# A change to a kernel

A Trainium2 kernel in raw Bass. Each change is traced through the code before it is run; then its result is given, and at the end why.

## The inputs

From the reference program:

~~~python
kernel_name = 'mk_prb_d1_jaxref_r8_4991f8'
~~~

The reference program's inputs, by name, type and shape:

~~~text
L0_attn_x: float32 [4, 512, 128]
L0_attn_A_log: float32 [64]
L0_attn_WB: float32 [64, 128]
L0_attn_bB: float32 [64]
L0_attn_WC: float32 [64, 128]
L0_attn_bC: float32 [64]
L0_attn_Wd: float32 [1, 128]
L0_attn_bd: float32 [1]
L0_attn_Wo: float32 [128, 64]
L0_attn_bo: float32 [128]
L0_ffn_input_ids: int32 [2, 64]
L0_ffn_gate_w: float32 [16, 128]
L0_ffn_gate_b: float32 [16]
L0_ffn_w13: float32 [16, 128, 128]
L0_ffn_w2: float32 [16, 128, 64]
L0_ffn_w13_s: float32 [128, 128]
L0_ffn_w2_s: float32 [128, 64]
~~~

## The kernel

This version passes the check below. Parts that the changes do not touch are left out, as marked.

~~~python
from contextlib import ExitStack
import numpy as np
import concourse.bass as bass
from concourse import mybir
F32 = mybir.dt.float32
F32R = mybir.dt.float32r
BF16 = mybir.dt.bfloat16
ALU = mybir.AluOpType
ACT = mybir.ActivationFunctionType
AX_X = mybir.AxisListType.X
P = 128
BATCH, SEQ, D = 4, 512, 128
STATES = 64
EXPERTS, INTER, TOPK = 16, 64, 4
ROUTE_SCALE = 2.5
ATTN_EPS, LN_EPS = 1e-6, 1e-5
TILE = SEQ
TILES = BATCH
SUB = TILE // P
BLOCKS = TILES * SUB
PAIRS = EXPERTS // 2
STEPS = PAIRS + 1
GROUPS = BATCH // 2
ROUTE = EXPERTS + 2
PARTS = 3
ROW = EXPERTS + 1
KSEL = PARTS * ROW
TAKEN = -3.0e38
FILLER = -2.0e38
WIDE = EXPERTS + 8 - TOPK
C_ROUTE = 0
C_UP = C_ROUTE + ROUTE
C_SHARED = C_UP + PAIRS * 256
C_B = C_SHARED + 256
C_DOWN = C_B + 256
C_TAIL = C_DOWN + PAIRS * 128
C_END = C_TAIL + 256
LOADS = [(0, C_UP + 256), (C_UP + 256, C_UP + 4 * 256), (C_UP + 4 * 256, C_DOWN), (C_DOWN, C_END)]
PIECES = [(0, C_UP + 256)] + [(C_UP + 256 * e, C_UP + 256 * (e + 1)) for e in range(1, PAIRS)] + [
    (C_SHARED, C_DOWN), (C_DOWN, C_DOWN + 512), (C_DOWN + 512, C_TAIL), (C_TAIL, C_END)]
V_ALOG, V_BB, V_BO, V_BD, V_GB = 0, 1, 2, 3, 4
V_END = V_GB + EXPERTS
SELECTORS = PAIRS + 2
SILU_BUFS = 3
V_BUFS = 18
H_BUFS = 3
SPLIT_BUFS = 4
TAILS = [((1, 6), 0), ((2, 3), 1), ((3, 1), 2), ((3, 5), 3)]
LEAD = 2
def piece_of(column):
    return next(n for n, (a, b) in enumerate(PIECES) if a <= column < b)
def load_of(piece):
    return next(n for n, (a, b) in enumerate(LOADS) if a <= PIECES[piece][0] < b)
DOWNS = [(b, e) for b in range(TILES) for e in range(PAIRS)]
for after, b in TAILS:
    DOWNS.insert(DOWNS.index(after) + 1, (b, PAIRS))
LAST_OF = [max(p for p, (tile, _) in enumerate(DOWNS) if tile == b) for b in range(TILES)]
FIRST_OF = [min(p for p, (tile, _) in enumerate(DOWNS) if tile == b) for b in range(TILES)]
START = """
stats0 split0 norm0 stats1 turn0 split1 norm1 up0 split2 stats2 turn1 up1 norm2 split3 up2 stats3 turn2 split4 up3
norm3 split5 up4 turn3 logits0 logits1 up5 split6 logits2 split7 up6 logits3 up7 consts0 split8 route0 up8 route1
up9 route2 split9 up10 route3 up11 route4 split10 up12 route5 up13 route6 split11 up14 route7 up15 soft0 route8 up16 soft1 route9
up17 soft2 route10 spread0"""
ATTENTION = ["delta0 delta1 decay0 bproj0 bproj1 attn0", "attn1 attn2", "attn3 attn4", "attn5 attn6", "attn7", "attn8",
             "attn10 attn11", "attn12 attn13", "attn14 attn15", "attn16", "attn17", "attn18"]
def make_plan():
    plan = [(x.rstrip("0123456789"), int(x[len(x.rstrip("0123456789")):])) for x in START.split()]
    attention = [x.split() for x in ATTENTION]
    down, cast = 0, 0
    total = TILES * STEPS
    first_up = 1 + max(n for what, n in plan if what == "up")
    for j in range(first_up, total + 1):
        if j < total:
            plan.append(("up", j))
        if attention:
            plan += [(x.rstrip("0123456789"), int(x[len(x.rstrip("0123456789")):])) for x in attention.pop(0)]
        upto = (j - first_up + 1) * total // (total - first_up) if j < total else total
        while down < upto:
            while cast < min(total, down + 1 + LEAD) and (DOWNS[cast][0] * STEPS + DOWNS[cast][1] < j or j == total):
                plan.append(("cast", cast))
                cast += 1
            if down == cast:
                break
            plan.append(("down", down))
            if down in LAST_OF:
                plan.append(("out", LAST_OF.index(down)))
            down += 1
    assert not attention
    assert down == total
    for b in range(TILES):
        assert plan.index(("attn", 10 * (b // 2) + 8)) < plan.index(("cast", DOWNS.index((b, PAIRS))))
    ahead = 0
    for what, n in plan:
        ahead += what == "up" and n % STEPS < PAIRS
        ahead -= what == "cast" and DOWNS[n][1] < PAIRS
        assert ahead <= V_BUFS
    return plan
def build(nc, x_rows, x_cols, weights, vectors, sel, ident, out):
    plan = make_plan()
    with ExitStack() as ctx:
        def sb(name, shape, dt=F32):
            return ctx.enter_context(nc.sbuf_tensor(name, shape, dt))
        def sem(name):
            return ctx.enter_context(nc.semaphore(name))
        xr = sb("xr", [P, BLOCKS, D])
        xt = sb("xt", [P, BATCH * SEQ])
        w = sb("w", [P, C_END])
        wh = sb("wh", [P, C_END], F32R)
        wl = sb("wl", [P, C_END], F32R)
        vec = sb("vec", [P, V_END])
        sels = sb("sels", [KSEL, SELECTORS, P], BF16)
        idf = sb("idf", [P, P])
# ... lines 113 to 120 left out
        xh = sb("xh", [P, BATCH * SEQ], F32R)
        xl = sb("xl", [P, BATCH * SEQ], F32R)
# ... lines 123 to 132 left out
        a_neg = sb("a_neg", [P, 1])
        a_eps = sb("a_eps", [P, 1])
        a_rec = sb("a_rec", [P, 1])
        bb_rec = sb("bb_rec", [P, 1])
        lexp = sb("lexp", [P, BLOCKS, EXPERTS])
        lexp1 = sb("lexp1", [P, BLOCKS, EXPERTS])
        scores = sb("scores", [P, BLOCKS, EXPERTS])
        biased = sb("biased", [P, BLOCKS, WIDE])
        top8 = sb("top8", [P, BLOCKS, 8])
# ... lines 142 to 156 left out
        tail = sb("tail", [P, TILES, TILE])
        sels_in = tail[0:KSEL, 0:3, :].rearrange("k t n -> k (t n)")[:, 0:SELECTORS * P].rearrange(
            "k (s n) -> k s n", s=SELECTORS)
        ones = sb("ones", [P, TILE])
        zeros = sb("zeros", [P, TILE])
        da = sb("da", [P, GROUPS, TILE])
        ct = sb("ct", [P, GROUPS, TILE + 1])
        ct_eps = sb("ct_eps", [P, GROUPS, TILE])
        ct_rec = sb("ct_rec", [P, GROUPS, TILE])
        bs = sb("bs", [P, GROUPS, TILE])
        db = sb("db", [P, GROUPS, TILE])
        z, s, state = ct_eps, da, bs
        y = sb("y", [P, 2, TILE])
        def bank(name):
            return ctx.enter_context(nc.psum_tensor(name, [P, TILE], F32))
        gate_ps = [bank("gate0"), bank("gate1")]
        up_ps = [bank("up0"), bank("up1")]
        cast_ps = bank("cast")
        y_ps = [bank("y0"), bank("y1")]
        misc_ps = bank("misc")
        turn_ps = [y_ps[0], y_ps[1], cast_ps, y_ps[0]]
        logits = misc_ps[:, 0:BLOCKS * ROUTE].rearrange("p (q r) -> p q r", r=ROUTE)
        spread_ps = [y_ps[1], misc_ps]
        pair_ps = [y_ps[1], misc_ps]
        consts_done = sem("consts_done")
        x_in = [sem(f"x_in{b}") for b in range(TILES)]
        w_in = [sem(f"w_in{n}") for n in range(len(LOADS))]
        const_in = sem("const_in")
        xt_in = sem("xt_in")
# ... lines 186 to 193 left out
        xl_done = sem("xl_done")
        wh_done = sem("wh_done")
        wl_done = sem("wl_done")
        logits_done = sem("logits_done")
        zb_done = sem("zb_done")
        exp_done = sem("exp_done")
# ... lines 200 to 202 left out
        routed_done = sem("routed_done")
        a_done = sem("a_done")
        spread_done = sem("spread_done")
        routed_t_done = sem("routed_t_done")
        delta_done = sem("delta_done")
        da_done = sem("da_done")
        b_done = sem("b_done")
        bs_done = sem("bs_done")
        ct_done = sem("ct_done")
        ct_eps_done = sem("ct_eps_done")
        db_done = sem("db_done")
        rec_done = sem("rec_done")
# ... lines 215 to 217 left out
        attn_done = sem("attn_done")
# ... lines 219 to 224 left out
        hl_done = sem("hl_done")
        down_done = sem("down_done")
        y_done = sem("y_done")
        y_out = [sem("y_out0"), sem("y_out1")]
        block = ctx.enter_context(nc.Block())
        def position(i):
            return DOWNS.index(divmod(i, PAIRS))
        def cols(b):
            return slice(b * TILE, (b + 1) * TILE)
        def shared_half(b):
            return slice(64, 128) if b % 2 == 0 else slice(0, 64)
        def attn_half(b):
            return slice(0, 64) if b % 2 == 0 else slice(64, 128)
        @block.sync
        def _(sp):
            sp.dma_start(xr[:, 0:SUB, :], x_rows[:, 0:SUB, :]).then_inc(x_in[0], 16)
            for b in range(1, TILES):
                sp.dma_start(xr[:, b * SUB:(b + 1) * SUB, :],
                             x_rows[:, b * SUB:(b + 1) * SUB, :]).then_inc(x_in[b], 16)
                if b == 1:
                    sp.dma_start(vec[:], vectors).then_inc(const_in, 16)
                    sp.dma_start(sels_in, sel).then_inc(const_in, 16)
            sp.dma_start(xt[:], x_cols).then_inc(xt_in, 16)
            for b in range(TILES):
                sp.wait_ge(y_done, b + 1)
                sp.dma_start(out[:, cols(b)], y[:, b % 2, :]).then_inc(y_out[b % 2], 16)
            for n in range(2):
                sp.wait_ge(y_out[n], 16 * TILES // 2)
        @block.gpsimd
        def _(pool):
            steps = [0]
            def link(ins):
                steps[0] += 1
                ins.then_inc(pool_step, 1)
                pool.wait_ge(pool_step, steps[0])
            pool.memset(minus_half[:], -0.5).then_inc(filled, 1)
            pool.memset(ones[:], 1.0).then_inc(filled, 1)
            pool.memset(zeros[:], 0.0).then_inc(filled, 1)
            pool.memset(ct[:, :, 0:1], 1.0).then_inc(filled, 1)
            pool.memset(biased[:, :, EXPERTS:WIDE], FILLER).then_inc(filled, 1)
            pool.wait_ge(filled, 5)
            for what, n in plan:
                if what == "stats":
                    q = slice(n * SUB, (n + 1) * SUB)
                    pool.wait_ge(var_done, n + 1)
                    pool.tensor_tensor(rstd[:, q], var_eps[:, q], minus_half[:], ALU.pow).then_inc(rstd_done, 1)
                if what == "split":
                    a, b = PIECES[n]
                    pool.wait_ge(wh_done, n + 1)
                    pool.tensor_tensor(wl[:, a:b], w[:, a:b], wh[:, a:b].bitcast(F32),
                                       ALU.subtract).then_inc(wl_done, 1)
                if what == "attn" and n % 10 == 1:
                    g = n // 10
                    pool.wait_ge(ct_done, g + 1)
                    pool.tensor_scalar(ct_eps[:, g, :], ct[:, g, 0:TILE], ATTN_EPS, 1.0, ALU.add,
                                       ALU.mult).then_inc(ct_eps_done, 1)
                if what == "attn" and n % 10 == 6:
                    g = n // 10
                    pool.wait_ge(rec_done, 4 * (g + 1))
                    pool.wait_ge(db_done, g + 1)
                    pool.tensor_tensor(z[:, g, :], db[:, g, :], ct_rec[:, g, :], ALU.mult).then_inc(z_done, 1)
                if what == "attn" and n % 10 == 7:
                    g = n // 10
                    pool.wait_ge(s_done, g + 1)
                    pool.tensor_tensor(state[:, g, :], ct[:, g, 0:TILE], s[:, g, :],
                                       ALU.mult).then_inc(state_done, 1)
                if what == "cast":
                    b, e = DOWNS[n]
                    pool.wait_ge(hh_done, n + 1)
                    if n >= SPLIT_BUFS:
                        pool.wait_ge(down_done, n - SPLIT_BUFS + 1)
                    src = h[:, (b * PAIRS + e) % H_BUFS, :] if e < PAIRS else tail[:, b, :]
                    pool.tensor_tensor(hl[:, n % SPLIT_BUFS, :], src, hh[:, n % SPLIT_BUFS, :].bitcast(F32),
                                       ALU.subtract).then_inc(hl_done, 1)
        @block.scalar
        def _(act):
            steps = [0]
            def link(ins):
                steps[0] += 1
                ins.then_inc(act_step, 1)
                act.wait_ge(act_step, steps[0])
            for n, (a, b) in enumerate(LOADS):
                act.dma_start(w[:, a:b], weights[:, a:b]).then_inc(w_in[n], 16)
                if n == 0:
                    act.dma_start(idf[:], ident).then_inc(const_in, 16)
            act.preload_act_table_set("silu_and_others")
            for what, n in plan:
                if what == "norm" and n > 0:
                    act.wait_ge(shift_done, n)
                    for q in range(n * SUB, (n + 1) * SUB):
                        last = act.activation(xr[:, q, :], xr[:, q, :], ACT.Identity, bias=shift[:, q:q + 1],
                                              scale=rstd[:, q:q + 1])
                    last.then_inc(norm_act, 1)
                if what == "split":
                    a, b = PIECES[n]
                    act.wait_ge(w_in[load_of(n)], 16)
                    act.activation(wh[:, a:b], w[:, a:b], ACT.Copy).then_inc(wh_done, 1)
                if what == "consts":
                    act.wait_ge(const_in, 48)
                    act.activation(sels[:], sels_in, ACT.Copy).then_inc(consts_done, 1)
                    act.activation(idb[:], idf[:], ACT.Copy).then_inc(consts_done, 1)
                if what == "turn":
                    act.wait_ge(turned, n + 1)
                    act.activation(xh[:, cols(n)], turn_ps[n][:], ACT.Copy).then_inc(xh_done, 1)
                if what == "route" and n == 0:
                    act.preload_act_table_set("natural_log_exp_and_others")
                    act.wait_ge(zb_done, 1)
                    act.activation(lexp[:], logits[:, :, 0:EXPERTS], ACT.Exp, scale=-1.0).then_inc(exp_done, 1)
                    link(act.activation(zabs[:], zb[:], ACT.Abs))
                    link(act.activation(zexp[:], zabs[:], ACT.Exp, scale=-1.0))
                    act.activation(zln[:], zexp[:], ACT.Ln, bias=1.0).then_inc(exp_done, 1)
                    act.preload_act_table_set("silu_and_others")
                if what == "spread":
                    for m in range(2):
                        act.wait_ge(spread_done, m + 1)
                        act.activation(routed_t[:, 2 * m * TILE:(2 * m + 2) * TILE],
                                       spread_ps[m][:].bitcast(BF16)[0:KSEL, :], ACT.Copy).then_inc(routed_t_done, 1)
                if what == "decay":
                    act.preload_act_table_set("natural_log_exp_and_others")
                    act.wait_ge(a_done, 1)
                    for g in range(GROUPS):
                        act.wait_ge(delta_done, g + 1)
                        act.activation(da[:, g, :], pair_ps[g][:], ACT.Exp, scale=a_neg[:, 0:1]).then_inc(da_done, 1)
                    act.preload_act_table_set("silu_and_others")
                if what == "bproj":
                    act.wait_ge(b_done, n + 1)
                    act.activation(bs[:, n, :], pair_ps[n][:], ACT.Identity, bias=bb_rec[:, 0:1],
                                   scale=a_rec[:, 0:1]).then_inc(bs_done, 1)
                if what == "up":
                    b, e = divmod(n, STEPS)
                    act.wait_ge(up_done, n + 1)
                    if n >= SILU_BUFS:
                        act.wait_ge(v_done, n - SILU_BUFS + 1)
                    if e < PAIRS:
                        act.activation(silu[:, n % SILU_BUFS, :], gate_ps[n % 2][:], ACT.Silu).then_inc(silu_done, 1)
                    else:
                        act.activation(silu[shared_half(b), n % SILU_BUFS, :], gate_ps[n % 2][attn_half(b), :],
                                       ACT.Silu).then_inc(silu_done, 1)
                if what == "cast":
# ... lines 364 to 366 left out
                    else:
                        act.wait_ge(v_done, b * STEPS + STEPS)
                        act.wait_ge(attn_done, b + 1)
                    if n >= SPLIT_BUFS:
                        act.wait_ge(down_done, n - SPLIT_BUFS + 1)
                    src = h[:, (b * PAIRS + e) % H_BUFS, :] if e < PAIRS else tail[:, b, :]
                    act.activation(hh[:, n % SPLIT_BUFS, :], src, ACT.Copy).then_inc(hh_done, 1)
        @block.vector
        def _(dve):
            steps = [0]
            def link(ins):
                steps[0] += 1
                ins.then_inc(dve_step, 1)
                dve.wait_ge(dve_step, steps[0])
            for what, n in plan:
                if what == "stats":
                    dve.wait_ge(x_in[n], 16)
                    qs = range(n * SUB, (n + 1) * SUB)
                    for q in qs:
# ... lines 386 to 394 left out
                if what == "norm" and n == 0:
                    dve.wait_ge(rstd_done, 1)
                    dve.wait_ge(var_done, 1)
                    for q in range(SUB):
                        last = dve.tensor_scalar(xr[:, q, :], xr[:, q, :], neg_mean[:, q:q + 1],
                                                 rstd[:, q:q + 1], ALU.add, ALU.mult)
                    last.then_inc(norm_done, 1)
                if what == "norm" and n > 0:
                    q = slice(n * SUB, (n + 1) * SUB)
                    dve.wait_ge(rstd_done, n + 1)
                    dve.tensor_tensor(shift[:, q], neg_mean[:, q], rstd[:, q], ALU.mult).then_inc(shift_done, 1)
                if what == "turn":
                    dve.wait_ge(xh_done, n + 1)
                    dve.tensor_tensor(xl[:, cols(n)], turn_ps[n][:], xh[:, cols(n)].bitcast(F32),
                                      ALU.subtract).then_inc(xl_done, 1)
                if what == "route" and n == 0:
                    dve.wait_ge(const_in, 48)
                    dve.wait_ge(logits_done, TILES)
                    dve.wait_ge(filled, 5)
                    dve.tensor_copy(zb[:, BLOCKS:BLOCKS + 1], vec[:, V_ALOG:V_ALOG + 1])
                    dve.tensor_scalar(zb[:, 0:BLOCKS], logits[:, :, EXPERTS], vec[:, V_BD:V_BD + 1], None,
                                      ALU.add).then_inc(zb_done, 1)
                if what == "route" and n == 1:
                    dve.wait_ge(exp_done, 1)
                    link(dve.tensor_scalar(lexp1[:], lexp[:], 1.0, None, ALU.add))
                if what == "route" and n in (1, 2):
# ... lines 421 to 445 left out
                if what == "soft" and n == 0:
                    dve.wait_ge(exp_done, 2)
                    link(dve.tensor_scalar(zexp1[:], zexp[:], 1.0, None, ALU.add))
                    link(dve.scalar_tensor_tensor(out=zlost[:], in0=zexp1[:], scalar=1.0, in1=zexp[:],
# ... lines 450 to 452 left out
                if what == "soft" and n == 1:
                    link(dve.tensor_tensor(zlog1p[:], zln[:], zfix[:], ALU.subtract))
                    link(dve.scalar_tensor_tensor(out=softplus[:], in0=zb[:], scalar=0.0, in1=zlog1p[:], op0=ALU.max,
                                                  op1=ALU.add))
                    link(dve.tensor_copy(routed[:, :, EXPERTS], softplus[:, 0:BLOCKS]))
                if what == "soft" and n == 2:
                    link(dve.tensor_scalar(a_neg[:], softplus[:, BLOCKS:BLOCKS + 1], -1.0, None, ALU.mult))
                    link(dve.tensor_scalar(a_eps[:], a_neg[:], ATTN_EPS, None, ALU.add))
                    link(dve.reciprocal(a_rec[:], a_eps[:]))
                    dve.tensor_tensor(bb_rec[:], vec[:, V_BB:V_BB + 1], a_rec[:], ALU.mult).then_inc(a_done, 1)
                if what == "route" and n == 9:
                    link(dve.tensor_copy(routed16[:, :, 0, :], routed[:]))
                    link(dve.tensor_tensor(rest1[:], routed[:], routed16[:, :, 0, :], ALU.subtract))
                    link(dve.tensor_copy(routed16[:, :, 1, :], rest1[:]))
                if what == "route" and n == 10:
                    link(dve.tensor_tensor(rest2[:], rest1[:], routed16[:, :, 1, :], ALU.subtract))
                    dve.tensor_copy(routed16[:, :, 2, :], rest2[:]).then_inc(routed_done, 1)
                if what == "attn":
                    g, part = divmod(n, 10)
                    if part == 0:
                        dve.wait_ge(da_done, g + 1)
                        dve.tensor_tensor_scan(ct[:, g, 1:TILE + 1], da[:, g, :], zeros[:], 1.0, ALU.mult,
                                               ALU.add).then_inc(ct_done, 1)
                    if part == 1:
                        dve.wait_ge(bs_done, g + 1)
                        dve.scalar_tensor_tensor(out=db[:, g, :], in0=da[:, g, :], scalar=1.0, in1=bs[:, g, :],
                                                 op0=ALU.subtract, op1=ALU.mult).then_inc(db_done, 1)
                    if 2 <= part < 6:
                        c = slice((part - 2) * P, (part - 1) * P)
                        dve.wait_ge(ct_eps_done, g + 1)
                        dve.reciprocal(ct_rec[:, g, c], ct_eps[:, g, c]).then_inc(rec_done, 1)
                    if part == 7:
                        dve.wait_ge(z_done, g + 1)
                        dve.tensor_tensor_scan(s[:, g, :], ones[:], z[:, g, :], 0.0, ALU.mult,
                                               ALU.add).then_inc(s_done, 1)
                    if part == 8:
                        dve.wait_ge(state_done, g + 1)
                        for b in (2 * g, 2 * g + 1):
                            half = attn_half(b)
                            dve.wait_ge(consts_done, 1)
                            dve.tensor_tensor(tail[half, b, :], ct[half, g, 0:TILE], state[half, g, :],
                                              ALU.mult).then_inc(attn_done, 1)
                if what == "up":
                    b, e = divmod(n, STEPS)
                    dve.wait_ge(silu_done, n + 1)
                    if e < PAIRS:
                        dve.tensor_tensor(v[:, (b * PAIRS + e) % V_BUFS, :], silu[:, n % SILU_BUFS, :],
                                          up_ps[n % 2][:], ALU.mult).then_inc(v_done, 1)
                    else:
                        half = shared_half(b)
                        dve.wait_ge(consts_done, 1)
                        dve.tensor_tensor(tail[half, b, :], silu[half, n % SILU_BUFS, :], gate_ps[n % 2][half, :],
                                          ALU.mult).then_inc(v_done, 1)
                if what == "cast" and DOWNS[n][1] < PAIRS:
                    b, e = DOWNS[n]
# ... lines 508 to 512 left out
                    dve.tensor_tensor(h[:, i % H_BUFS, :], v[:, i % V_BUFS, :], cast_ps[:],
                                      ALU.mult).then_inc(h_done, 1)
                if what == "out":
                    dve.wait_ge(down_done, LAST_OF[n] + 1)
                    dve.wait_ge(xt_in, 16)
                    if n >= 2:
                        dve.wait_ge(y_out[n % 2], 16 * (n // 2))
                    dve.scalar_tensor_tensor(out=y[:, n % 2, :], in0=y_ps[n % 2][:], scalar=vec[:, V_BO:V_BO + 1],
                                             in1=xt[:, cols(n)], op0=ALU.add, op1=ALU.add).then_inc(y_done, 1)
        @block.tensor
        def _(pe):
            def product(dst, column, width, moving, first=True, last=True, lo_moving=None):
                h_, l_ = wh[:, column:column + width], wl[:, column:column + width]
                pe.matmul(dst, h_, moving, start=first, stop=False)
                pe.matmul(dst, l_, moving, start=False, stop=False)
                return pe.matmul(dst, h_, lo_moving, start=False, stop=last)
            for what, n in plan:
                if what == "turn":
                    if n == 0:
                        pe.wait_ge(const_in, 48)
                        pe.wait_ge(norm_done, 1)
                    else:
                        pe.wait_ge(norm_act, n)
                    if n == 3:
                        pe.wait_ge(xl_done, 1)
                    for q in range(SUB):
                        last = pe.transpose(turn_ps[n][:, q * P:(q + 1) * P], xr[:, n * SUB + q, :], idf[:])
                    last.then_inc(turned, 1)
                if what == "logits":
                    pe.wait_ge(xl_done, n + 1)
                    pe.wait_ge(wl_done, 1)
                    r = slice(C_ROUTE, C_ROUTE + ROUTE)
                    for q in range(n * SUB, (n + 1) * SUB):
                        t = slice(q * P, (q + 1) * P)
                        pe.matmul(logits[:, q, :], xh[:, t], wh[:, r], start=True, stop=False)
                        pe.matmul(logits[:, q, :], xl[:, t], wh[:, r], start=False, stop=False)
                        last = pe.matmul(logits[:, q, :], xh[:, t], wl[:, r], start=False, stop=True)
                    last.then_inc(logits_done, 1)
                if what == "spread":
                    pe.wait_ge(consts_done, 2)
                    pe.wait_ge(routed_done, 1)
                    pe.wait_ge(xl_done, 2)
                    for m in range(2):
                        for q in range(BLOCKS // 2):
                            last = pe.transpose(spread_ps[m][:].bitcast(BF16)[0:KSEL, q * P:(q + 1) * P],
                                                routed16[:, m * BLOCKS // 2 + q, :, :].rearrange("p a r -> p (a r)"),
                                                idb[:])
                        last.then_inc(spread_done, 1)
                if what == "delta":
                    pe.wait_ge(routed_t_done, 2)
                    pe.matmul(pair_ps[n][:], sels[:, PAIRS, :], routed_t[:, cols(2 * n)], start=True, stop=False)
                    pe.matmul(pair_ps[n][:], sels[:, PAIRS + 1, :], routed_t[:, cols(2 * n + 1)], start=False,
                              stop=True).then_inc(delta_done, 1)
                if what == "bproj":
                    pe.wait_ge(da_done, n + 1)
                    pe.wait_ge(wl_done, piece_of(C_B) + 1)
                    for m in range(2):
                        c = cols(2 * n + m)
                        last = product(pair_ps[n][:], C_B + m * P, P, xh[:, c], first=m == 0, last=m == 1,
                                       lo_moving=xl[:, c])
                    last.then_inc(b_done, 1)
                if what == "up":
                    b, e = divmod(n, STEPS)
                    c = cols(b)
                    pe.wait_ge(xl_done, b + 1)
                    if n >= 2:
                        pe.wait_ge(v_done, n - 1)
                    if e < PAIRS:
                        pe.wait_ge(wl_done, piece_of(C_UP + 256 * e) + 1)
                        product(gate_ps[n % 2][:], C_UP + 256 * e, P, xh[:, c], lo_moving=xl[:, c])
                        last = product(up_ps[n % 2][:], C_UP + 256 * e + P, P, xh[:, c], lo_moving=xl[:, c])
                    else:
                        pe.wait_ge(wl_done, piece_of(C_SHARED) + 1)
                        last = product(gate_ps[n % 2][:], C_SHARED + (b % 2) * P, P, xh[:, c], lo_moving=xl[:, c])
                    last.then_inc(up_done, 1)
                if what == "cast" and DOWNS[n][1] < PAIRS:
                    b, e = DOWNS[n]
                    i = b * PAIRS + e
                    pe.wait_ge(routed_t_done, 2)
                    pe.wait_ge(xl_done, 3)
                    if i:
                        pe.wait_ge(h_done, i)
                    pe.matmul(cast_ps[:], sels[:, e, :], routed_t[:, cols(b)], start=True,
                              stop=True).then_inc(cast_done, 1)
                if what == "down":
                    b, e = DOWNS[n]
                    pe.wait_ge(hl_done, n + 1)
                    if e == 0:
                        pe.wait_ge(wl_done, len(PIECES))
                        if b == 0:
                            pe.wait_ge(xl_done, 4)
                        if b == 1:
                            pe.wait_ge(bs_done, 1)
                        if b >= 2:
                            pe.wait_ge(y_done, b - 1)
                    column = C_DOWN + P * e if e < PAIRS else C_TAIL + P * (b % 2)
                    product(y_ps[b % 2][:], column, P, hh[:, n % SPLIT_BUFS, :], first=n == FIRST_OF[b], last=n == LAST_OF[b],
                            lo_moving=hl[:, n % SPLIT_BUFS, :]).then_inc(down_done, 1)
def layouts(a):
    zero = np.zeros((P, STATES), np.float32)
    x = a["L0_attn_x"].reshape(BATCH * SEQ, D)
    w13, w2 = a["L0_ffn_w13"], a["L0_ffn_w2"]
    gate_up = w13.reshape(PAIRS, 2, 2, INTER, D).transpose(4, 0, 2, 1, 3).reshape(D, PAIRS * 256)
    down = w2.reshape(PAIRS, 2, D, INTER).transpose(1, 3, 0, 2).reshape(P, PAIRS * D)
    gate_s, up_s = a["L0_ffn_w13_s"][:INTER].T, a["L0_ffn_w13_s"][INTER:].T
    wb, wo, w2_s, wd = a["L0_attn_WB"].T, a["L0_attn_Wo"].T, a["L0_ffn_w2_s"].T, a["L0_attn_Wd"].T
    weights = np.concatenate([
        a["L0_ffn_gate_w"].T, wd, wd, gate_up, gate_s, up_s, up_s, gate_s, wb, zero, zero, wb, down,
        np.concatenate([wo, w2_s]), np.concatenate([w2_s, wo])], axis=1)
    vectors = np.concatenate([
        np.tile(a["L0_attn_A_log"], 2)[:, None], np.tile(a["L0_attn_bB"], 2)[:, None], a["L0_attn_bo"][:, None],
        np.tile(a["L0_attn_bd"], P)[:, None], np.tile(a["L0_ffn_gate_b"][None, :], (P, 1))], axis=1)
    sel = np.zeros((KSEL, SELECTORS, P), np.float32)
    for part in range(PARTS):
        for e in range(EXPERTS):
            sel[part * ROW + e, e // 2, (e % 2) * INTER:(e % 2 + 1) * INTER] = 1
        sel[part * ROW + EXPERTS, PAIRS, 0:STATES] = 1
        sel[part * ROW + EXPERTS, PAIRS + 1, STATES:P] = 1
    return {
        "x_rows": x.reshape(BLOCKS, P, D).transpose(1, 0, 2),
        "x_cols": x.T,
        "weights": weights,
        "vectors": vectors,
        "sel": sel,
        "ident": np.eye(P, dtype=np.float32),
    }
def kernel(**inputs):
    import concourse.bacc as bacc
    from concourse.bass_utils import run_bass_kernel_spmd
    arrays = {k: np.ascontiguousarray(v) for k, v in layouts({k: np.asarray(v) for k, v in inputs.items()}).items()}
    nc = bacc.Bacc("TRN2", target_bir_lowering=False, num_devices=1)
    args = [nc.dram_tensor(k, v.shape, mybir.dt.from_np(v.dtype), kind="ExternalInput").ap()
            for k, v in arrays.items()]
    out = nc.dram_tensor("out", (D, BATCH * SEQ), F32, kind="ExternalOutput").ap()
    build(nc, *args, out)
    result = run_bass_kernel_spmd(nc, [arrays], core_ids=[0]).results[0]["out"]
    return np.ascontiguousarray(result.T).reshape(BATCH, SEQ, D)
~~~

## The check

Each version is built for the chip and then run in the instruction-level simulator with its race detector on. The run must end, and the outputs must be finite and agree with the reference within bounds. A version can fail by a data race, a semaphore race, a deadlock, NaN or inf, wrong values, a read of memory that it has not written, or a refusal by the build. The simulator fills memory that was never written with NaN and refuses most reads of bytes that still belong to an earlier tile.

## Change 1, to the kernel above

~~~diff
--- before.py
+++ after.py
@@ -21,23 +21,23 @@
 PAIRS = EXPERTS // 2
 STEPS = PAIRS + 1
 GROUPS = BATCH // 2
-ROUTE = EXPERTS + 2
+ROUTE = EXPERTS + 1
 PARTS = 3
 ROW = EXPERTS + 1
 KSEL = PARTS * ROW
 TAKEN = -3.0e38
 FILLER = -2.0e38
 WIDE = EXPERTS + 8 - TOPK
-C_ROUTE = 0
-C_UP = C_ROUTE + ROUTE
-C_SHARED = C_UP + PAIRS * 256
-C_B = C_SHARED + 256
-C_DOWN = C_B + 256
+C_PROJ = 3 * 256
+C_SHARED = (PAIRS + 1) * 256
+C_DOWN = C_SHARED + 256
 C_TAIL = C_DOWN + PAIRS * 128
 C_END = C_TAIL + 256
-LOADS = [(0, C_UP + 256), (C_UP + 256, C_UP + 4 * 256), (C_UP + 4 * 256, C_DOWN), (C_DOWN, C_END)]
-PIECES = [(0, C_UP + 256)] + [(C_UP + 256 * e, C_UP + 256 * (e + 1)) for e in range(1, PAIRS)] + [
-    (C_SHARED, C_DOWN), (C_DOWN, C_DOWN + 512), (C_DOWN + 512, C_TAIL), (C_TAIL, C_END)]
+LOADS = [(0, 512), (512, 1536), (1536, C_DOWN), (C_DOWN, C_END)]
+PIECES = [(c, c + 256) for c in range(0, C_DOWN, 256)] + [(C_DOWN, C_DOWN + 512), (C_DOWN + 512, C_TAIL),
+                                                          (C_TAIL, C_END)]
+def up_column(e):
+    return 256 * e if 256 * e < C_PROJ else 256 * (e + 1)
 V_ALOG, V_BB, V_BO, V_BD, V_GB = 0, 1, 2, 3, 4
 V_END = V_GB + EXPERTS
 SELECTORS = PAIRS + 2
@@ -57,11 +57,11 @@
 LAST_OF = [max(p for p, (tile, _) in enumerate(DOWNS) if tile == b) for b in range(TILES)]
 FIRST_OF = [min(p for p, (tile, _) in enumerate(DOWNS) if tile == b) for b in range(TILES)]
 START = """
-stats0 split0 norm0 stats1 turn0 split1 norm1 up0 split2 stats2 turn1 up1 norm2 split3 up2 stats3 turn2 split4 up3
-norm3 split5 up4 turn3 logits0 logits1 up5 split6 logits2 split7 up6 logits3 up7 consts0 split8 route0 up8 route1
-up9 route2 split9 up10 route3 up11 route4 split10 up12 route5 up13 route6 split11 up14 route7 up15 soft0 route8 up16 soft1 route9
-up17 soft2 route10 spread0"""
-ATTENTION = ["delta0 delta1 decay0 bproj0 bproj1 attn0", "attn1 attn2", "attn3 attn4", "attn5 attn6", "attn7", "attn8",
+stats0 split0 stats1 norm0 turn0 stats2 norm1 split1 stats3 up0 split2 norm2 turn1 up1 norm3 split3 turn2 up2
+proj0 turn3 split4 up3 proj1 split5 up4 proj2 split6 up5 proj3 split7 up6 logits0 split8 up7 split9 consts0 up8 route0
+up9 route1 up10 route2 split10 up11 route3 up12 route4 up13 route5 split11 up14 route6 up15 route7 split12
+up16 soft0 route8 up17 soft1 route9 up18 soft2 route10 spread0"""
+ATTENTION = ["delta0 delta1 decay0 attn0", "attn1 attn2", "attn3 attn4", "attn5 attn6", "attn7", "attn8",
              "attn10 attn11", "attn12 attn13", "attn14 attn15", "attn16", "attn17", "attn18"]
 def make_plan():
     plan = [(x.rstrip("0123456789"), int(x[len(x.rstrip("0123456789")):])) for x in START.split()]
@@ -133,7 +133,7 @@
         a_neg = sb("a_neg", [P, 1])
         a_eps = sb("a_eps", [P, 1])
         a_rec = sb("a_rec", [P, 1])
-        bb_rec = sb("bb_rec", [P, 1])
+        logits_t = sb("logits_t", [ROUTE, BATCH * SEQ])
         lexp = sb("lexp", [P, BLOCKS, EXPERTS])
         lexp1 = sb("lexp1", [P, BLOCKS, EXPERTS])
         scores = sb("scores", [P, BLOCKS, EXPERTS])
@@ -166,7 +166,6 @@
         bs = sb("bs", [P, GROUPS, TILE])
         db = sb("db", [P, GROUPS, TILE])
         z, s, state = ct_eps, da, bs
-        y = sb("y", [P, 2, TILE])
         def bank(name):
             return ctx.enter_context(nc.psum_tensor(name, [P, TILE], F32))
         gate_ps = [bank("gate0"), bank("gate1")]
@@ -174,8 +173,9 @@
         cast_ps = bank("cast")
         y_ps = [bank("y0"), bank("y1")]
         misc_ps = bank("misc")
-        turn_ps = [y_ps[0], y_ps[1], cast_ps, y_ps[0]]
-        logits = misc_ps[:, 0:BLOCKS * ROUTE].rearrange("p (q r) -> p q r", r=ROUTE)
+        turn_ps = [y_ps[0], y_ps[1], y_ps[0], y_ps[1]]
+        proj_ps = [misc_ps, cast_ps, misc_ps, cast_ps]
+        logits = y_ps[0][:, 0:BLOCKS * ROUTE].rearrange("p (q r) -> p q r", r=ROUTE)
         spread_ps = [y_ps[1], misc_ps]
         pair_ps = [y_ps[1], misc_ps]
         consts_done = sem("consts_done")
@@ -206,8 +206,9 @@
         routed_t_done = sem("routed_t_done")
         delta_done = sem("delta_done")
         da_done = sem("da_done")
-        b_done = sem("b_done")
+        proj_done = sem("proj_done")
         bs_done = sem("bs_done")
+        logits_t_done = sem("logits_t_done")
         ct_done = sem("ct_done")
         ct_eps_done = sem("ct_eps_done")
         db_done = sem("db_done")
@@ -225,7 +226,7 @@
         hl_done = sem("hl_done")
         down_done = sem("down_done")
         y_done = sem("y_done")
-        y_out = [sem("y_out0"), sem("y_out1")]
+        y_out = [sem(f"y_out{b}") for b in range(TILES)]
         block = ctx.enter_context(nc.Block())
         def position(i):
             return DOWNS.index(divmod(i, PAIRS))
@@ -237,19 +238,28 @@
             return slice(0, 64) if b % 2 == 0 else slice(64, 128)
         @block.sync
         def _(sp):
-            sp.dma_start(xr[:, 0:SUB, :], x_rows[:, 0:SUB, :]).then_inc(x_in[0], 16)
-            for b in range(1, TILES):
-                sp.dma_start(xr[:, b * SUB:(b + 1) * SUB, :],
-                             x_rows[:, b * SUB:(b + 1) * SUB, :]).then_inc(x_in[b], 16)
-                if b == 1:
-                    sp.dma_start(vec[:], vectors).then_inc(const_in, 16)
-                    sp.dma_start(sels_in, sel).then_inc(const_in, 16)
+            def load_x(b):
+                sp.dma_start(xr[:, b * SUB:(b + 1) * SUB, :], x_rows[:, b * SUB:(b + 1) * SUB, :]).then_inc(x_in[b], 16)
+            def load_w(n):
+                a, b = LOADS[n]
+                sp.dma_start(w[:, a:b], weights[:, a:b]).then_inc(w_in[n], 16)
+            load_x(0)
+            load_w(0)
+            load_x(1)
+            sp.dma_start(idf[:], ident).then_inc(const_in, 16)
+            load_x(2)
+            load_w(1)
+            load_x(3)
+            load_w(2)
+            sp.dma_start(vec[:], vectors).then_inc(const_in, 16)
+            sp.dma_start(sels_in, sel).then_inc(const_in, 16)
+            load_w(3)
             sp.dma_start(xt[:], x_cols).then_inc(xt_in, 16)
             for b in range(TILES):
                 sp.wait_ge(y_done, b + 1)
-                sp.dma_start(out[:, cols(b)], y[:, b % 2, :]).then_inc(y_out[b % 2], 16)
-            for n in range(2):
-                sp.wait_ge(y_out[n], 16 * TILES // 2)
+                sp.dma_start(out[:, cols(b)], xt[:, cols(b)]).then_inc(y_out[b], 16)
+            for b in range(TILES):
+                sp.wait_ge(y_out[b], 16)
         @block.gpsimd
         def _(pool):
             steps = [0]
@@ -303,10 +313,6 @@
                 steps[0] += 1
                 ins.then_inc(act_step, 1)
                 act.wait_ge(act_step, steps[0])
-            for n, (a, b) in enumerate(LOADS):
-                act.dma_start(w[:, a:b], weights[:, a:b]).then_inc(w_in[n], 16)
-                if n == 0:
-                    act.dma_start(idf[:], ident).then_inc(const_in, 16)
             act.preload_act_table_set("silu_and_others")
             for what, n in plan:
                 if what == "norm" and n > 0:
@@ -346,10 +352,15 @@
                         act.wait_ge(delta_done, g + 1)
                         act.activation(da[:, g, :], pair_ps[g][:], ACT.Exp, scale=a_neg[:, 0:1]).then_inc(da_done, 1)
                     act.preload_act_table_set("silu_and_others")
-                if what == "bproj":
-                    act.wait_ge(b_done, n + 1)
-                    act.activation(bs[:, n, :], pair_ps[n][:], ACT.Identity, bias=bb_rec[:, 0:1],
-                                   scale=a_rec[:, 0:1]).then_inc(bs_done, 1)
+                if what == "proj":
+                    act.wait_ge(proj_done, n + 1)
+                    half, other = attn_half(n), shared_half(n)
+                    act.activation(logits_t[:, cols(n)], proj_ps[n][other.start:other.start + ROUTE, :], ACT.Copy).then_inc(
+                        logits_t_done, 1)
+                    if n == 0:
+                        act.wait_ge(const_in, 48)
+                    act.activation(bs[half, n // 2, :], proj_ps[n][half, :], ACT.Identity,
+                                   bias=vec[half, V_BB:V_BB + 1]).then_inc(bs_done, 1)
                 if what == "up":
                     b, e = divmod(n, STEPS)
                     act.wait_ge(up_done, n + 1)
@@ -409,7 +420,7 @@
                                       ALU.subtract).then_inc(xl_done, 1)
                 if what == "route" and n == 0:
                     dve.wait_ge(const_in, 48)
-                    dve.wait_ge(logits_done, TILES)
+                    dve.wait_ge(logits_done, 1)
                     dve.wait_ge(filled, 5)
                     dve.tensor_copy(zb[:, BLOCKS:BLOCKS + 1], vec[:, V_ALOG:V_ALOG + 1])
                     dve.tensor_scalar(zb[:, 0:BLOCKS], logits[:, :, EXPERTS], vec[:, V_BD:V_BD + 1], None,
@@ -458,8 +469,7 @@
                 if what == "soft" and n == 2:
                     link(dve.tensor_scalar(a_neg[:], softplus[:, BLOCKS:BLOCKS + 1], -1.0, None, ALU.mult))
                     link(dve.tensor_scalar(a_eps[:], a_neg[:], ATTN_EPS, None, ALU.add))
-                    link(dve.reciprocal(a_rec[:], a_eps[:]))
-                    dve.tensor_tensor(bb_rec[:], vec[:, V_BB:V_BB + 1], a_rec[:], ALU.mult).then_inc(a_done, 1)
+                    dve.reciprocal(a_rec[:], a_eps[:]).then_inc(a_done, 1)
                 if what == "route" and n == 9:
                     link(dve.tensor_copy(routed16[:, :, 0, :], routed[:]))
                     link(dve.tensor_tensor(rest1[:], routed[:], routed16[:, :, 0, :], ALU.subtract))
@@ -474,7 +484,7 @@
                         dve.tensor_tensor_scan(ct[:, g, 1:TILE + 1], da[:, g, :], zeros[:], 1.0, ALU.mult,
                                                ALU.add).then_inc(ct_done, 1)
                     if part == 1:
-                        dve.wait_ge(bs_done, g + 1)
+                        dve.wait_ge(bs_done, 2 * (g + 1))
                         dve.scalar_tensor_tensor(out=db[:, g, :], in0=da[:, g, :], scalar=1.0, in1=bs[:, g, :],
                                                  op0=ALU.subtract, op1=ALU.mult).then_inc(db_done, 1)
                     if 2 <= part < 6:
@@ -487,11 +497,13 @@
                                                ALU.add).then_inc(s_done, 1)
                     if part == 8:
                         dve.wait_ge(state_done, g + 1)
+                        dve.wait_ge(a_done, 1)
                         for b in (2 * g, 2 * g + 1):
                             half = attn_half(b)
                             dve.wait_ge(consts_done, 1)
-                            dve.tensor_tensor(tail[half, b, :], ct[half, g, 0:TILE], state[half, g, :],
-                                              ALU.mult).then_inc(attn_done, 1)
+                            dve.scalar_tensor_tensor(out=tail[half, b, :], in0=ct[half, g, 0:TILE],
+                                                     scalar=a_rec[half, 0:1], in1=state[half, g, :], op0=ALU.mult,
+                                                     op1=ALU.mult).then_inc(attn_done, 1)
                 if what == "up":
                     b, e = divmod(n, STEPS)
                     dve.wait_ge(silu_done, n + 1)
@@ -515,9 +527,7 @@
                 if what == "out":
                     dve.wait_ge(down_done, LAST_OF[n] + 1)
                     dve.wait_ge(xt_in, 16)
-                    if n >= 2:
-                        dve.wait_ge(y_out[n % 2], 16 * (n // 2))
-                    dve.scalar_tensor_tensor(out=y[:, n % 2, :], in0=y_ps[n % 2][:], scalar=vec[:, V_BO:V_BO + 1],
+                    dve.scalar_tensor_tensor(out=xt[:, cols(n)], in0=y_ps[n % 2][:], scalar=vec[:, V_BO:V_BO + 1],
                                              in1=xt[:, cols(n)], op0=ALU.add, op1=ALU.add).then_inc(y_done, 1)
         @block.tensor
         def _(pe):
@@ -533,25 +543,31 @@
                         pe.wait_ge(norm_done, 1)
                     else:
                         pe.wait_ge(norm_act, n)
-                    if n == 3:
-                        pe.wait_ge(xl_done, 1)
+                    if n >= 2:
+                        pe.wait_ge(xl_done, n - 1)
                     for q in range(SUB):
                         last = pe.transpose(turn_ps[n][:, q * P:(q + 1) * P], xr[:, n * SUB + q, :], idf[:])
                     last.then_inc(turned, 1)
+                if what == "proj":
+                    pe.wait_ge(xl_done, n + 1)
+                    pe.wait_ge(wl_done, piece_of(C_PROJ) + 1)
+                    if n >= 2:
+                        pe.wait_ge(bs_done, n - 1)
+                    product(proj_ps[n][:], C_PROJ + P * (n % 2), P, xh[:, cols(n)],
+                            lo_moving=xl[:, cols(n)]).then_inc(proj_done, 1)
                 if what == "logits":
-                    pe.wait_ge(xl_done, n + 1)
-                    pe.wait_ge(wl_done, 1)
-                    r = slice(C_ROUTE, C_ROUTE + ROUTE)
-                    for q in range(n * SUB, (n + 1) * SUB):
-                        t = slice(q * P, (q + 1) * P)
-                        pe.matmul(logits[:, q, :], xh[:, t], wh[:, r], start=True, stop=False)
-                        pe.matmul(logits[:, q, :], xl[:, t], wh[:, r], start=False, stop=False)
-                        last = pe.matmul(logits[:, q, :], xh[:, t], wl[:, r], start=False, stop=True)
+                    pe.wait_ge(xl_done, 3)
+                    for b in range(TILES):
+                        pe.wait_ge(logits_t_done, b + 1)
+                        for q in range(b * SUB, (b + 1) * SUB):
+                            last = pe.transpose(logits[:, q, :], logits_t[:, q * P:(q + 1) * P],
+                                                idf[0:ROUTE, 0:ROUTE])
                     last.then_inc(logits_done, 1)
                 if what == "spread":
                     pe.wait_ge(consts_done, 2)
                     pe.wait_ge(routed_done, 1)
-                    pe.wait_ge(xl_done, 2)
+                    pe.wait_ge(xl_done, 4)
+                    pe.wait_ge(bs_done, 3)
                     for m in range(2):
                         for q in range(BLOCKS // 2):
                             last = pe.transpose(spread_ps[m][:].bitcast(BF16)[0:KSEL, q * P:(q + 1) * P],
@@ -563,14 +579,6 @@
                     pe.matmul(pair_ps[n][:], sels[:, PAIRS, :], routed_t[:, cols(2 * n)], start=True, stop=False)
                     pe.matmul(pair_ps[n][:], sels[:, PAIRS + 1, :], routed_t[:, cols(2 * n + 1)], start=False,
                               stop=True).then_inc(delta_done, 1)
-                if what == "bproj":
-                    pe.wait_ge(da_done, n + 1)
-                    pe.wait_ge(wl_done, piece_of(C_B) + 1)
-                    for m in range(2):
-                        c = cols(2 * n + m)
-                        last = product(pair_ps[n][:], C_B + m * P, P, xh[:, c], first=m == 0, last=m == 1,
-                                       lo_moving=xl[:, c])
-                    last.then_inc(b_done, 1)
                 if what == "up":
                     b, e = divmod(n, STEPS)
                     c = cols(b)
@@ -578,9 +586,9 @@
                     if n >= 2:
                         pe.wait_ge(v_done, n - 1)
                     if e < PAIRS:
-                        pe.wait_ge(wl_done, piece_of(C_UP + 256 * e) + 1)
-                        product(gate_ps[n % 2][:], C_UP + 256 * e, P, xh[:, c], lo_moving=xl[:, c])
-                        last = product(up_ps[n % 2][:], C_UP + 256 * e + P, P, xh[:, c], lo_moving=xl[:, c])
+                        pe.wait_ge(wl_done, piece_of(up_column(e)) + 1)
+                        product(gate_ps[n % 2][:], up_column(e), P, xh[:, c], lo_moving=xl[:, c])
+                        last = product(up_ps[n % 2][:], up_column(e) + P, P, xh[:, c], lo_moving=xl[:, c])
                     else:
                         pe.wait_ge(wl_done, piece_of(C_SHARED) + 1)
                         last = product(gate_ps[n % 2][:], C_SHARED + (b % 2) * P, P, xh[:, c], lo_moving=xl[:, c])
@@ -589,7 +597,7 @@
                     b, e = DOWNS[n]
                     i = b * PAIRS + e
                     pe.wait_ge(routed_t_done, 2)
-                    pe.wait_ge(xl_done, 3)
+                    pe.wait_ge(bs_done, 4)
                     if i:
                         pe.wait_ge(h_done, i)
                     pe.matmul(cast_ps[:], sels[:, e, :], routed_t[:, cols(b)], start=True,
@@ -600,24 +608,24 @@
                     if e == 0:
                         pe.wait_ge(wl_done, len(PIECES))
                         if b == 0:
-                            pe.wait_ge(xl_done, 4)
+                            pe.wait_ge(exp_done, 1)
                         if b == 1:
-                            pe.wait_ge(bs_done, 1)
+                            pe.wait_ge(da_done, 1)
                         if b >= 2:
                             pe.wait_ge(y_done, b - 1)
                     column = C_DOWN + P * e if e < PAIRS else C_TAIL + P * (b % 2)
                     product(y_ps[b % 2][:], column, P, hh[:, n % SPLIT_BUFS, :], first=n == FIRST_OF[b], last=n == LAST_OF[b],
                             lo_moving=hl[:, n % SPLIT_BUFS, :]).then_inc(down_done, 1)
 def layouts(a):
-    zero = np.zeros((P, STATES), np.float32)
     x = a["L0_attn_x"].reshape(BATCH * SEQ, D)
     w13, w2 = a["L0_ffn_w13"], a["L0_ffn_w2"]
     gate_up = w13.reshape(PAIRS, 2, 2, INTER, D).transpose(4, 0, 2, 1, 3).reshape(D, PAIRS * 256)
     down = w2.reshape(PAIRS, 2, D, INTER).transpose(1, 3, 0, 2).reshape(P, PAIRS * D)
     gate_s, up_s = a["L0_ffn_w13_s"][:INTER].T, a["L0_ffn_w13_s"][INTER:].T
     wb, wo, w2_s, wd = a["L0_attn_WB"].T, a["L0_attn_Wo"].T, a["L0_ffn_w2_s"].T, a["L0_attn_Wd"].T
+    route = np.concatenate([a["L0_ffn_gate_w"].T, wd, np.zeros((D, STATES - ROUTE), np.float32)], axis=1)
     weights = np.concatenate([
-        a["L0_ffn_gate_w"].T, wd, wd, gate_up, gate_s, up_s, up_s, gate_s, wb, zero, zero, wb, down,
+        gate_up[:, :C_PROJ], wb, route, route, wb, gate_up[:, C_PROJ:], gate_s, up_s, up_s, gate_s, down,
         np.concatenate([wo, w2_s]), np.concatenate([w2_s, wo])], axis=1)
     vectors = np.concatenate([
         np.tile(a["L0_attn_A_log"], 2)[:, None], np.tile(a["L0_attn_bB"], 2)[:, None], a["L0_attn_bo"][:, None],
~~~

### Trace

1. The diff in order.
 - ROUTE becomes 17. The weight columns before C_DOWN become 256-wide pieces, C_PROJ=768, with `up_column`.
 - START and ATTENTION: new order, `proj0..3` added, `bproj` gone, START runs to up18.
 - SBUF: `bb_rec` and `y` go, `logits_t` [17,2048] arrives.
 - PSUM: `turn_ps` = y0,y1,y0,y1; `proj_ps` = misc,cast,misc,cast; `logits` moves to y0.
 - Semaphores: `proj_done` and `logits_t_done` are new, `y_out` becomes four.
 - SP: issues all loads and sends the output from `xt`.
 - ACT: loses its loads; `proj` writes `logits_t` and `bs`.
 - DVE: `logits_done` 1, `a_done` from the reciprocal, `bs_done` 2(g+1), `a_rec` in `tail`, result written into `xt`.
 - PE: turn, proj, logits, spread, up, cast and down waits altered.
 - `layouts`: new column order with `route`.

2. Do host columns match device columns? 768 of `gate_up`, then wb 64, route 64, route 64, wb 64 end at 1024. The remaining 1280 end at 2304 = C_SHARED, the shared 256 at 2560 = C_DOWN, then 1024 and 256 give 3840 = C_END. Route is 16+1+47=64. `up_column(2)`=512, `up_column(3)`=1024, `up_column(7)`=2048. They match.

3. Do the projection halves agree? For n=0 output partitions 0–63 are wb and 64–127 route; `attn_half(0)` is 0:64 and `other.start` is 64. For n=1 route is low and wb high, and `half` is 64:128, `other.start` 0. `bs[half, n // 2, :]` fills group n//2 from both batches, so `bs_done` 2 covers group 0 and 4 covers group 1. Moving 64..80 to partitions 0..16 on ScalarE is the kind of shift that the shared `silu` activation already makes.

4. Are weight pieces ready? There are 10+3=13 pieces and START lists split0 to split12. proj needs `wl_done` 4, and split3 precedes proj0. up3 needs piece 4, and split4 comes just before it; up7 needs piece 8 after split8; up8 needs piece 9 after split9. Loads: pieces 0–1 load 0, 2–5 load 1, 6–9 load 2, 10–12 load 3. All are issued on SP before its first `y_done` wait. `const_in` still receives three 16s, so 48 means all three landed.

5. Can the new order block? Each wait was matched to an earlier plan item or an earlier stage of the same one.
 - norm1 needs rstd 2 from stats1; turn2 needs `xl_done` 1; turn3 needs `xl_done` 2 and `norm_act` 3, both earlier.
 - proj2 needs `bs_done` 1 and proj3 `bs_done` 2, from ACT's proj0 and proj1.
 - logits0 needs `logits_t_done` up to 4; proj3 is earlier. route0 follows logits0.
 
 No cycle appears.

6. Does `make_plan` hold its asserts? up18 is the last in START, so first_up=19. Pair ups 0..18 less 8 and 17 give 17; up19 makes 18, equal to V_BUFS. In that trip upto is 36//17=2, so casts 0..3 run and lower it to 14. ATTENTION's 12 entries fall at j=19..30, attn8 at 24, attn18 at 30. Tail 0 is DOWNS index 15, cast when down is 13, in the j=25 trip (upto 14). Tail 2 is index 28, cast at down 26, j=31 (upto 27). Both come after their attention. Tail 3 is (3,8)=35, blocked until j=36, where the last trip finishes. The asserts hold.

7. Is y0 free for each user? turn0's readers finish by `xl_done` 1 (DVE waits `xh_done`), then turn2 writes. logits waits `xl_done` 3. DVE reads `logits` for `zb`, then ACT for `lexp` after `zb_done`. down on tile 0 waits `exp_done` 1, and its hl chain also runs through `routed_done`. Tile 2 waits `y_done` 1. No overlap remains.

8. y1: turn1, turn3, spread, delta0, tile 1. turn3 waits `xl_done` 2, spread `xl_done` 4, delta0 `routed_t_done` 2, tile 1 `da_done` 1, which is ACT's read of `pair_ps[0]`. Tile 3 waits `y_done` 2.

9. misc and cast: proj2 overwrites misc after `bs_done` 1, whose ACT read follows the `logits_t` read of the same bank on the FIFO queue. spread waits `bs_done` 3 for proj2. cast waits `bs_done` 4 for proj3. delta1 waits for both spread copies. The banks close.

10. Is the logits transpose legal? Input [17,128], identity [17,17], output [128,17] fp32 in 272 columns of one bank, under 512. The data is fp32, so the Trainium skill's page "PSUM — Partial Sum Buffer", which warns about pairing in 1- and 2-byte transposes, raises nothing here. `idf` landed before turn0. All 17 rows are written by ACT before the read.

11. Is moving `a_rec` exact in algebra? Formerly bs was (Bx+bB)·a_rec. db, z, s and state are linear in bs, and a_rec is constant per partition, so scaling at `tail` gives the same value. DVE waits `a_done` 1, which the reciprocal itself increments; `a_neg` was linked earlier, so decay's wait still covers it. The three SBUF inputs of the new instruction start on the same partition.

12. Do the aliases still hold, with `bs` filled early? `state` overwrites `bs` only after `s_done`, and s needs z, which needs `db_done`, the last read of bs. The bias `vec` is covered by `const_in` 48 at proj0. `tail` still waits `consts_done` 1, so `sels_in` is read first.

13. Output: `out=xt[:, cols(n)]` with `in1` the same bytes is fully overlapping elementwise, after `xt_in` 16. The DMA follows `y_done` b+1, and tiles use separate columns, so dropping the `y_out` wait exposes nothing. The four final waits of 16 match one DMA each.

14. Space: +8192 for `logits_t`, −4096 for `y`, −216 for three weight tensors, −4 for `bb_rec`: about +3876 bytes per partition. Several allocations lie in left-out lines, so the total cannot be formed; this stays a residual risk rather than a finding.

15. No fault follows from the printed lines. The riskiest new access is logits in y0 against the first down product, closed by `pe.wait_ge(exp_done, 1)`. The forecast is a pass, with unseen SBUF room as the main doubt.

Verdict before the run: it passes the check (chance of passing: 84 in 100).

### Result

The version passed the check.

## Why change 1 passed

A near version failed with a data race:

~~~text
PsumBankConflict: PSUM bank conflict (core 0): PE WRITE(y0) and the earlier PE WRITE(y0) both use PSUM bank 5, partitions 0-31, and nothing orders them: the earlier instruction is PE instruction #74 and engine PE is only synchronized with PE instructions through #64. PSUM collision: two Tensor Engine matmuls from different row tiles (stationary operands at SBUF partitions 64 and 0, tiling mode 32x128) write the same PSUM bank quadrant (partitions 0-127 and 0-127) without ordering. The PE array runs different row tiles of one tiling mode concurrently; on trn2 this is NRT error 1004 (PSUM_COLLISION) at 4 or more fp32 columns per matmul and silently wrong sums at 1-2 columns.
[cut]
~~~

From that version to this one (the hunks that bear on the fault; 5 others are left out):

~~~diff
--- before.py
+++ after.py
@@ -134,5 +134,5 @@
         a_eps = sb("a_eps", [P, 1])
         a_rec = sb("a_rec", [P, 1])
-        logits_t = sb("logits_t", [P, GROUPS, TILE])
+        logits_t = sb("logits_t", [ROUTE, BATCH * SEQ])
         lexp = sb("lexp", [P, BLOCKS, EXPERTS])
         lexp1 = sb("lexp1", [P, BLOCKS, EXPERTS])
@@ -357,5 +356,5 @@
                     act.wait_ge(proj_done, n + 1)
                     half, other = attn_half(n), shared_half(n)
-                    act.activation(logits_t[other, n // 2, :], proj_ps[n][other, :], ACT.Copy).then_inc(
+                    act.activation(logits_t[:, cols(n)], proj_ps[n][other.start:other.start + ROUTE, :], ACT.Copy).then_inc(
                         logits_t_done, 1)
                     if n == 0:
@@ -563,8 +560,7 @@
                     for b in range(TILES):
                         pe.wait_ge(logits_t_done, b + 1)
-                        r = slice(shared_half(b).start, shared_half(b).start + ROUTE)
-                        for q in range(SUB):
-                            last = pe.transpose(logits[:, b * SUB + q, :], logits_t[r, b // 2, q * P:(q + 1) * P],
-                                                idf[r, r])
+                        for q in range(b * SUB, (b + 1) * SUB):
+                            last = pe.transpose(logits[:, q, :], logits_t[:, q * P:(q + 1) * P],
+                                                idf[0:ROUTE, 0:ROUTE])
                     last.then_inc(logits_done, 1)
                 if what == "spread":
~~~

The change is most fragile where sixteen small transposes fill `logits`, all in the one bank of `y_ps[0]`. A 17-row operand takes a 32-row tile of the PE array, and the Trainium skill says that the operands' start partition picks the row tile and that different row tiles may not access one PSUM bank at the same time. The message states the same rule.

In this version `logits_t[:, q * P:(q + 1) * P]` and `idf[0:ROUTE, 0:ROUTE]` both start at partition 0, so all sixteen share one row tile. ScalarE makes that so by copying `proj_ps[n][other.start:other.start + ROUTE, :]` to rows 0 to 16.

The near version kept the copy in place (`logits_t[other, n // 2, :]`) and transposed `logits_t[r, b // 2, ...]` with `idf[r, r]`. There `r` starts at 64 for even batches and 0 for odd ones: the message's "SBUF partitions 64 and 0, tiling mode 32x128". The pair is likely a batch 0 and a batch 1 transpose. `pe.wait_ge(logits_t_done, b + 1)` waits for ScalarE, and nothing there waits for PE's own earlier transposes.

On a chip. No chip run of this version is shown, and a pass in the simulator leaves that open.

The trace in hindsight. The forecast was right, but the trace did not test the risk that the near run exposes. 

Step 10 comes nearest: it checks shapes, dtype and the 272 columns, and leaves out which row tile the operands occupy. Step 3 follows the move from partitions 64..80 to 0..16, the line that keeps the bank safe, only as a lane shift. Step 15 names the down product after `exp_done` as the riskiest access.

Step 14 leaves SBUF room open because allocations are left out; the pass settles that the build fits. Step 7's hl chain rests partly on left-out cast lines.

To carry over. When small-K transposes or matmuls of one tiling mode write the same PSUM bank quadrant with no wait or explicit drain between them, check the start partition of each one's SBUF operands: different 32-row tiles collide even though all are TensorE instructions.
